# A change to a kernel

A Trainium2 kernel in raw Bass. Each change is traced through the code before it is run; then its result is given, and at the end why.

## The inputs

From the reference program:

~~~python
kernel_name = 'mk_xattn_ffn_d2_seqx_r8_2553f0'
~~~

The reference program's inputs, by name, type and shape:

~~~text
x: float32 [16, 64, 256]
ctx_512: float32 [16, 64, 64]
L0_ffn_router_w: float32 [8, 256]
L0_ffn_gate_w: float32 [8, 512, 256]
L0_ffn_up_w: float32 [8, 512, 256]
L0_ffn_down_w: float32 [8, 256, 512]
L1_xattn_Wq: float32 [2048, 256]
L1_xattn_w_kc_q: float32 [16, 128, 192]
L1_xattn_w_kc_kv: float32 [16, 128, 64]
L1_xattn_W_qr: float32 [16, 192, 64]
L1_xattn_W_kr: float32 [16, 64, 64]
L1_xattn_Wo: float32 [256, 2048]
L1_ffn_weight: float32 [256, 256]
L1_ffn_scale: float32 [256]
L1_ffn_expert_masks: float32 [32, 256, 256]
L1_ffn_router_w: float32 [32, 256]
~~~

## The kernel

This version passes the check below. Parts that the changes do not touch are left out, as marked.

~~~python
from contextlib import ExitStack
import numpy as np
import concourse.bass as bass
from concourse import mybir
F32, F32R, BF16, I32, U32 = mybir.dt.float32, mybir.dt.float32r, mybir.dt.bfloat16, mybir.dt.int32, mybir.dt.uint32
ALU, ACT, AX = mybir.AluOpType, mybir.ActivationFunctionType, mybir.AxisListType
P = 128
NT = 8
H = 256
S = 64
NPAIR = 16
NKV = 8
HD = 8
KVW = 2 * 2 * 4 * S
KV_TILE = KVW + 2 * NKV * 2 * (HD + 1)
EPS = 1e-5
MAGIC = 1.5 * 2.0 ** 23
NE = 8
# ... lines 19 to 21 left out
QMAX = 127.0
NE_D = 32
# ... lines 24 to 29 stand in the diff
QD = 192
NUNIT = 6
# ... lines 32 to 34 left out
SBUF_BASE, SBUF_END = 16512, 229344
C_IOTA, C_ROW, C_TILE, C_KCOS, C_KSIN, C_QCOS = 0, 128, 129, 137, 201, 265
C_W = C_QCOS + 3 * 2 * S
Q_SCALE = float(np.float32(1.0) / np.sqrt(np.float32(HD)))
class Chain:
    def __init__(self, eng, sem):
        self.eng, self.sem, self.base, self.n = eng, sem, 0, 0
# ... lines 42 to 47 left out
        self.base, self.n = self.start + i * per, 0
    def leave(self, trips, per):
        assert self.n == per, (self.n, per)
        self.base, self.n = self.start + trips * per, 0
class Routing:
    def __init__(self, sb, s, n_e, n_blk, choices):
        n = choices * NT
        self.n_e, self.n_blk, self.choices = n_e, n_blk, choices
        self.logits = sb(f"logits{s}", [P, NT, n_e])
        self.top = sb(f"top{s}", [P, NT, 8])
        self.top_i = sb(f"top_i{s}", [P, NT, 8], U32)
        self.top_f = sb(f"top_f{s}", [P, NT, choices])
        self.hot = sb(f"hot{s}", [P, choices, NT, n_e])
        self.hot_b = sb(f"hot_b{s}", [P, NT, n_e], BF16)
        self.base = sb(f"base{s}", [P, NT, n_e])
        self.counts = sb(f"counts{s}", [P, 3, n_e])
        self.counts_i = sb(f"counts_i{s}", [P, 2, n_e], I32)
        self.picked = sb(f"picked{s}", [P, NT, n_e])
        self.pos = sb(f"pos{s}", [P, 3, n])
        self.pos_i = sb(f"pos_i{s}", [P, n], I32)
        self.y_index = sb(f"y_index{s}", [P, n], U32)
        self.at_row = sb(f"at_row{s}", [P, n, P], BF16)
# ... lines 70 to 76 stand in the diff
        def sb(name, shape, dt=F32):
            n = int(np.prod(shape[1:])) * (2 if dt == BF16 else 4)
            at = place[0]
            place[0] = (at + n + 31) // 32 * 32
            places[name] = at
            return nc.alloc_sbuf_tensor_at(name, shape, dt, offset=at)
        def over(name, base, shape, dt):
            return nc.alloc_sbuf_tensor_at(name, shape, dt, offset=places[base])
        def sem(name):
            return ctx.enter_context(nc.semaphore(name))
        bank = [ctx.enter_context(nc.psum_tensor(f"bank{i}", [P, 512], F32)) for i in range(8)]
        X = sb("X", [P, NT, H])
        ctx_sb = sb("ctx_sb", [P, 3 * NT, S])
        ctxn, ctx2 = ctx_sb[:, 0:NT], ctx_sb[:, NT:]
        cst = sb("cst", [P, C_W])
        ident = sb("ident", [P, P], BF16)
        stats = sb("stats", [P, NT, 6])
        mv = sb("mv", [P, NT, 2])
        var = sb("var", [P, NT])
        half_bits = sb("half_bits", [P, NT], I32)
        rstd = sb("rstd", [P, NT])
        root_tmp = sb("root_tmp", [P, 2, NT])
        identf = sb("identf", [P, P])
        ones = sb("ones", [P, P])
        ones_b = sb("ones_b", [P, P], BF16)
        before = sb("before", [P, P], BF16)
# ... lines 103 to 108 stand in the diff
        kvr2 = sb("kvr2", [P, 2 * NT, S])
        kvrT = sb("kvrT", [P, NT * P])
# ... lines 111 to 116 left out
        w_mean = sb("w_mean", [P, NE, 3])
        W = sb("W", [P, NE, 3, 4 * H], BF16)
# ... lines 119 to 125 stand in the diff
        below2 = sb("below2", [P, NBLK, NE])
        block_w = sb("block_w", [P, 2, NBLK])
# ... lines 128 to 146 left out
        place[0] = a_place
        place[0] = a_place
# ... lines 149 to 159 left out
        place[0] = SBUF_END - 2 * 4 * NT * H
        XN = sb("XN", [P, NT, H])
        XNT = sb("XNT", [P, 2, NT * P])
        place[0] = b_place
        f_all = [sb(f"f_all{i}", [P, F_W]) for i in range(2)]
        f_rot = [sb(f"f_rot{i}", [S, R_W]) for i in range(2)]
# ... lines 166 to 212 stand in the diff
        x_loaded = [sem(f"x_loaded{i}") for i in range(NT // 2)]
        kv_loaded = [sem(f"kv_loaded{t}") for t in range(NT)]
# ... lines 215 to 228 left out
        XN_ready, XN_turned, XNT_ready, logits_ready = sem("XN_ready"), sem("XN_turned"), sem("XNT_ready"), sem("logits_ready")
        xs_ready, xq_ready, xrow_ready, xrow_stored = sem("xs_ready"), sem("xq_ready"), sem("xrow_ready"), sem("xrow_stored")
        gap_ready, gate_exp, hot_ready, counted = sem("gap_ready"), sem("gate_exp"), sem("hot_ready"), sem("counted")
        spots_ready, owner_summed, owner_ready = sem("spots_ready"), sem("owner_summed"), sem("owner_ready")
# ... lines 233 to 243 left out
        V_ready, V_done, M_ready, M_done = (sem(n) for n in ("V_ready", "V_done", "M_ready", "M_done"))
        q_ready, roped_ready, keyed, qrT_ready = (sem(n) for n in ("q_ready", "roped_ready", "keyed", "qrT_ready"))
# ... lines 246 to 257 stand in the diff
            return a[:, bass.ds(t, 1), :].rearrange("p a d -> p (a d)")
        def inverse_root(dve, link, lo=0, hi=NT):
            y, v, (a, b) = rstd[:, lo:hi], var[:, lo:hi], (root_tmp[:, i, lo:hi] for i in range(2))
            link(dve.tensor_scalar(half_bits[:, lo:hi], v.bitcast(I32), 1, None, ALU.arith_shift_right))
            link(dve.tensor_scalar(y.bitcast(I32), half_bits[:, lo:hi], -1.0, float(0x5F3759DF), ALU.mult, ALU.add))
            for _ in range(3):
                link(dve.tensor_tensor(a, y, y, ALU.mult))
                link(dve.scalar_tensor_tensor(b, a, -0.5, v, ALU.mult, ALU.mult))
                link(dve.scalar_tensor_tensor(y, b, 1.5, y, ALU.add, ALU.mult))
        def positions(dve, link, R, start, nth, B):
            n = R.choices * NT
            link(dve.tensor_tensor(R.base[:], R.base[:], start[:, None, :].to_broadcast([P, NT, R.n_e]), ALU.add))
            for k in range(R.choices):
                link(dve.tensor_tensor(R.picked[:], R.hot[:, k], R.base[:], ALU.mult))
                link(dve.tensor_reduce(R.pos[:, 0, k * NT:(k + 1) * NT], R.picked[:], AX.X, ALU.add))
            pos, lo, blk = (R.pos[:, i, :] for i in range(3))
            link(dve.tensor_copy(R.pos_i[:], pos))
            link(dve.tensor_scalar(R.pos_i[:], R.pos_i[:], 7, None, ALU.arith_shift_right))
            link(dve.tensor_copy(blk, R.pos_i[:]))
            link(dve.scalar_tensor_tensor(lo, blk, -float(P), pos, ALU.mult, ALU.add))
            link(dve.tensor_copy(R.y_index[:], pos))
            link(dve.tensor_tensor(R.of_block[:, 0], blk[:, :, None].to_broadcast([P, n, R.n_blk]),
                                   cst[:, None, C_IOTA:C_IOTA + R.n_blk].to_broadcast([P, n, R.n_blk]), ALU.is_equal))
            for k in range(R.choices):
                c = slice(k * NT, (k + 1) * NT)
                dve.tensor_tensor(R.of_block[:, 1, c], R.of_block[:, 0, c],
                                  cst[:, C_TILE:C_TILE + NT, None].to_broadcast([P, NT, R.n_blk]), ALU.mult)
            dve.tensor_scalar(R.of_block[:, 2], R.of_block[:, 0], cst[:, C_ROW:C_ROW + 1], None, ALU.mult)
            dve.tensor_tensor(R.at_row[:], lo[:, :, None].to_broadcast([P, n, P]),
# ... lines 287 to 302 stand in the diff
            for c in range(n):
                for part in (1, 2):
                    mm = pe.matmul(B[:, 0:R.n_blk], R.at_row[:, c, :], R.of_block[:, part, c, :],
                                   start=c == 0 and part == 1, stop=c == n - 1 and part == 2)
            mm.then_inc(owner_summed, 1)
        def best(dve, link, R):
            for t in range(NT):
                ins = dve.max(R.top[:, t, :], R.logits[:, t, :])
            link(ins)
            for t in range(NT):
                ins = dve.max_index(R.top_i[:, t, :], R.top[:, t, :], R.logits[:, t, :])
            link(ins)
        def mark(dve, link, R):
            link(dve.tensor_copy(R.top_f[:], R.top_i[:, :, 0:R.choices]))
            for k in range(R.choices):
                link(dve.tensor_tensor(R.hot[:, k], R.top_f[:, :, k:k + 1].to_broadcast([P, NT, R.n_e]),
                                       cst[:, None, C_IOTA:C_IOTA + R.n_e].to_broadcast([P, NT, R.n_e]), ALU.is_equal))
        @block.sync
        def _(sp):
# ... lines 322 to 344 left out
            def load_fold(u):
                sp.dma_start(f_all[u % 2][:], fold_in[u]).then_inc(f_loaded[u % 2], 16)
                sp.dma_start(f_rot[u % 2][:], rot_in[u]).then_inc(f_loaded[u % 2], 16)
            sp.wait_ge(raw_used, NE)
            for par in range(2):
                load_fold(par)
            sp.wait_ge(xrow_ready, 1)
            sp.dma_start(x_rows.rearrange("(t p) d -> p t d", p=P), xrow[:].bitcast(U32)).then_inc(xrow_stored, 16)
            for par in range(2):
                sp.sem_inc(y_stored[par], 16)
            with sp.Fori(0, NBLK // 2) as i:
                for par in range(2):
# ... lines 357 to 379 stand in the diff
            link(pool.memset(identf[:], 0.0))
            pool.affine_select(out=identf[:], in_=identf[:], compare_op=ALU.not_equal, fill=1.0, base=0,
                               pattern=[[-1, P]], channel_multiplier=1).then_inc(consts_built, 1)
            pool.memset(ones[:], 1.0).then_inc(consts_built, 1)
# ... lines 384 to 386 left out
            pool.memset(ones_b[:], 1.0).then_inc(bconsts_built, 1)
# ... lines 388 to 409 left out
            pool.wait_ge(owner_ready, 1)
            for j in range(NBLK):
# ... lines 412 to 414 left out
                pool.indirect_dma_start(out=xg[j % 4][:].bitcast(U32), out_offset=None, in_=x_rows,
                                        in_offset=bass.IndirectOffsetOnAxis(ap=RB.owner[:, j:j + 1], axis=0)).then_inc(gathered[j % 4], 16)
            for par in range(2):
                pool.wait_ge(y_stored[par], 16 * (NBLK // 2) + 16)
            for t in range(NT):
                for k in range(2):
# ... lines 421 to 435 stand in the diff
            pe.wait_ge(consts_built, 3)
            def keys(t, kvl, bb, kvhalf):
                at = (bb * 2 + kvhalf) * 4 * S
                return kv[32 * kvl:32 * kvl + 32, t, at:at + 4 * S]
            def values(t, bb, head):
                at = KVW + (bb * NKV + head) * 2 * (HD + 1)
# ... lines 442 to 535 left out
            for h in range(NT // 2):
# ... lines 537 to 540 left out
                mm.then_inc(XN_turned, 1)
            pe.wait_ge(r_ready, 1)
            for t in range(NT):
                pe.wait_ge(XNT_ready, t // 2 + 1)
                for k in range(2):
                    mm = pe.matmul(bank[3][:, 64 + t * NE:64 + (t + 1) * NE], XNT[:, k, t * P:(t + 1) * P], rT[:, k, :],
# ... lines 547 to 553 stand in the diff
            pe.sem_inc(h_turned, 2)
            def turn_rows(j, q, r):
# ... lines 556 to 714 left out
            rotated(NU - 1, 1)
            turn_probs(NU - 2)
# ... lines 717 to 792 stand in the diff
                return pe.value_load(pair_ei[0:1, bass.ds(g, 1)], min_val=0, max_val=(1 << E_BITS * PACK) - 1)
            with pe.Fori(0, NPAIR_D // 8) as i:
                packs = [experts_of(8 // PACK * i + g) for g in range(8 // PACK)]
                for r in range(8):
                    e = (packs[r // PACK] >> (E_BITS * (r % PACK))) & (NE_D - 1)
                    j = 8 * i + r
                    pe.wait_ge(pT_ready, j + 1)
# ... lines 800 to 806 stand in the diff
            def queries(t):
                act.wait_ge(q_turned, t + 1)
                act.activation(qT[t % 2][:].rearrange("p k n -> p (k n)"), bank[7][:, 0:2 * P], ACT.Copy).then_inc(qT_ready, 1)
            def exp(t, kvl):
# ... lines 811 to 813 left out
                act.activation(pnat[kvl][:], bank[kvl][:], ACT.Exp).then_inc(probs_ready, 1)
# ... lines 815 to 957 left out
            probs(NU - 2)
            contexts(NU - 2)
# ... lines 960 to 976 stand in the diff
            act.wait_ge(pairs_ready, 1)
            act.wait_ge(dgT_ready, NT)
            def blocks_of(g):
                return act.value_load(pair_bi[0:1, bass.ds(g, 1)], min_val=0, max_val=(1 << B_BITS * PACK) - 1)
            with act.Fori(0, NPAIR_D // 8) as i:
                packs = [blocks_of(8 // PACK * i + g) for g in range(8 // PACK)]
                for r in range(8):
                    b = (packs[r // PACK] >> (B_BITS * (r % PACK))) & (NT - 1)
                    act.wait_ge(z_ready, 8 * i + r + 1)
                    act.activation(pT_d[r % 4][:], dgT[:, bass.ds(b, 1), :].rearrange("p a n -> p (a n)"), ACT.Copy).then_inc(pT_ready, 1)
        @block.vector
        def _(dve):
# ... lines 989 to 991 left out
            def statistics(tiles):
                for t in tiles:
                    ins = dve.bn_stats(stats[:, t, :], X[:, t, :])
                link(ins)
# ... lines 996 to 1093 left out
            def normalise():
                aggregate()
                for t in range(NT):
                    ins = dve.tensor_scalar(XN[:, t, :], X[:, t, :], mv[:, t, 0:1], rstd[:, t:t + 1], ALU.subtract, ALU.mult)
                ins.then_inc(XN_ready, 1)
# ... lines 1099 to 1205 left out
            for t in range(NT):
                dve.wait_ge(y_back[t], 32)
                link(dve.scalar_tensor_tensor(X[:, t, :], yg[:, t, 0, :], gate[:, 0, t:t + 1], X[:, t, :], ALU.mult, ALU.add))
                dve.scalar_tensor_tensor(X[:, t, :], yg[:, t, 1, :], gate[:, 1, t:t + 1], X[:, t, :],
                                         ALU.mult, ALU.add).then_inc(x2_ready, 1)
# ... lines 1211 to 1213 left out
            for h in range(NT // 2):
                dve.wait_ge(XNT_ready, NT // 2 + h + 1)
                dve.tensor_tensor(XNT_lo[:, :, 2 * h * P:2 * (h + 1) * P], bank[h][:].rearrange("p (k n) -> p k n", k=2),
                                  XNT_hi[:, :, 2 * h * P:2 * (h + 1) * P].bitcast(F32), ALU.subtract).then_inc(XNT_split, 1)
# ... lines 1218 to 1223 stand in the diff
                less_max(u - 1, 0)
                rope(u, 4)
# ... lines 1226 to 1235 left out
            pair(NU - 1)
            for h in range(2):
# ... lines 1238 to 1292 stand in the diff
            link(dve.tensor_tensor(col(6), col(4), col(3), ALU.subtract))
            link(dve.scalar_tensor_tensor(col(6), col(6), 1.0, col(5), ALU.add, ALU.mult))
            dve.sem_inc(ecol_ready, 1)
# ... lines 1296 to 1298 left out
            dve.wait_ge(ecol_summed, 2)
# ... lines 1300 to 1305 left out
            dve.scalar_tensor_tensor(pair_hot[:, 1, :], iota[0:NE_D], col(8), pair_hot[:, 0, :], ALU.is_lt, ALU.mult).then_inc(ecol_ready, 1)
            dve.wait_ge(ecol_summed, 3)
# ... lines 1308 to 1331 stand in the diff
                packs = [blocks_of(8 // PACK * i + g) for g in range(8 // PACK)]
# ... lines 1333 to 1339 stand in the diff
def constants():
    c = np.zeros((P, C_W), np.float32)
# ... lines 1342 to 1365 left out
    return np.repeat(one, S, axis=1).view(np.float32)
def context_rows(c):
    c = np.asarray(c)
    rows = c.reshape(NT, P, S).transpose(1, 0, 2)
    per_half = np.tile(c.transpose(1, 0, 2), (2, 1, 1))
    return np.concatenate([rows, per_half], axis=1).reshape(P, 3 * NT * S)
# ... lines 1372 to 1381 left out
def expert_weights(gate_w, up_w, down_w):
# ... lines 1383 to 1388 stand in the diff
def rotation_weights(w_qr, w_kr):
    qr = np.asarray(w_qr).reshape(NU, 2, 2, QD // 2, S).transpose(0, 4, 1, 2, 3)
    both = np.stack([qr, qr[:, :, :, ::-1]], axis=2).reshape(NU, S, 4 * QD)
    return np.concatenate([both, np.asarray(w_kr).reshape(NU, P, S).transpose(0, 2, 1)], axis=2)
LAYOUTS = {
# ... lines 1394 to 1400 stand in the diff
    from concourse.bass_utils import run_bass_kernel_spmd
# ... lines 1402 to 1408 stand in the diff
    arrays, args = {}, []
    for name, shape in LAYOUTS.items():
# ... lines 1411 to 1417 left out
~~~

## The check

Each version is built for the chip and then run in the instruction-level simulator with its race detector on. The run must end, and the outputs must be finite and agree with the reference within bounds. A version can fail by a data race, a semaphore race, a deadlock, NaN or inf, wrong values, a read of memory that it has not written, or a refusal by the build. The simulator fills memory that was never written with NaN and refuses most reads of bytes that still belong to an earlier tile.

## Change 1, to the kernel above

~~~diff
--- before.py
+++ after.py
@@ -24,6 +24,9 @@
 PACK = 4
 E_BITS, B_BITS = 5, 3
 NPAIR_D = 40
+PAY = 2 * H + 1
+MASKS_EARLY = ((17, 20), (20, 23), (23, 26), (26, 29), (29, 32))
+MASKS_LATE = ((0, 4), (4, 8), (8, 12), (12, 17))
 NH = 16
 NU = NH // 2
 KD = 128
@@ -70,7 +73,7 @@
         self.of_block = sb(f"of_block{s}", [P, 3, n, n_blk], BF16)
         self.owner = sb(f"owner{s}", [P, n_blk], U32)
 def build(nc, x, ctx_in, cst_in, sel_in, kv_in, router_w, ffn_w, fold_in, rot_in,
-          weight, scale, masks, router_d, out):
+          weight_t, scale, masks_t, router_dt, out):
     with ExitStack() as ctx:
         places = {}
         place = [SBUF_BASE]
@@ -103,6 +106,7 @@
         before_e = sb("before_e", [NE_D, NE_D])
         row_max = sb("row_max", [P, 4, NT])
         mask_m = sb("mask_m", [P, 2 * P])
+        gate = sb("gate", [P, 2, NT])
         kvr_place = place[0]
         kvr = sb("kvr", [P, NT, 2, S])
         rot = sb("rot", [P, 2 * NT, S])
@@ -119,7 +123,6 @@
         r_raw = sb("r_raw", [NE, H])
         rT = sb("rT", [P, 2, NE])
         RB = Routing(sb, "_b", NE, NBLK, 2)
-        gate = sb("gate", [P, 2, NT])
         below = sb("below", [P, NBLK, NE])
         block_e = sb("block_e", [P, NBLK])
         block_ei = sb("block_ei", [P, NBLK], U32)
@@ -166,47 +169,68 @@
         def fold_part(i, lo, n):
             return f_all[i][:, lo:lo + 2 * n].rearrange("p (h n) -> p h n", h=2)
         f_wq, f_kcq, f_wo, f_kv = ([fold_part(i, lo, n) for i in range(2)] for lo, n in ((0, H), (2 * H, QD), (2 * H + 2 * QD, H), (4 * H + 2 * QD, S)))
-        AW_lo = [sb(f"AW_lo{i}", [P, 2, 2 * QD], F32R) for i in range(2)]
-        MW = [sb(f"MW{i}", [P, 2, 2 * P]) for i in range(2)]
-        roped = [sb(f"roped{i}", [P, 2, 512]) for i in range(NUNIT)]
+        VW = sb("VW", [P, NU, H])
+        ctxT = sb("ctxT", [P, NU, NT * P])
         XNT_hi = sb("XNT_hi", [P, 2, NT * P], F32R)
         XNT_lo = over("XNT_lo", "XNT", [P, 2, NT * P], F32R)
         qrT = sb("qrT", [P, NT * P])
         prob = sb("prob", [P, NT, 2, S])
         probT = sb("probT", [P, NT * P])
         s_stat = sb("s_stat", [P, 2, 3, NT])
+        WE = sb("WE", [P, NE_D, 2 * H])
+        WE_k = WE[:].rearrange("p e (k o) -> p e k o", k=2)
         c_last, place[0] = place[0], kvr_place
         AW_hi = [sb(f"AW_hi{i}", [P, 2, 2 * QD], F32R) for i in range(2)]
+        place[0] = places["WE"]
+        AW_lo = [sb(f"AW_lo{i}", [P, 2, 2 * QD], F32R) for i in range(2)]
+        MW = [sb(f"MW{i}", [P, 2, 2 * P]) for i in range(2)]
+        roped = [sb(f"roped{i}", [P, 2, 512]) for i in range(NUNIT)]
+        assert place[0] <= places["WE"] + MASKS_EARLY[0][0] * 2 * H * 4
         place[0] = c_last
-        VW = sb("VW", [P, NU, H])
-        ctxT = sb("ctxT", [P, NU, NT * P])
-        c_end = place[0]
+        w_raw = sb("w_raw", [P, 2, H])
+        wT = sb("wT", [P, 2 * H])
+        o_scale = sb("o_scale", [P, H])
+        rdT = sb("rdT", [P, 2, NE_D])
+        rd_c = sb("rd_c", [P, 2, NE_D])
+        xT = [sb(f"xT{i}", [P, 2 * P]) for i in range(2)]
+        pair_v = sb("pair_v", [NE_D, 4, P])
+        pT_d = [sb(f"pT_d{i}", [P, 2 * P]) for i in range(2)]
+        assert place[0] <= SBUF_END - 2 * 4 * NT * H
         place[0] = b_place
-        WE = sb("WE", [P, NE_D, 2, H])
-        assert place[0] <= c_last
-        RD = Routing(sb, "_d", NE_D, NT, 1)
-        l_exp = sb("l_exp", [P, NT, NE_D])
-        top_w = sb("top_w", [P, 2, NT])
+        pay = sb("pay", [P, NT, PAY])
+        assert place[0] <= places["VW"]
+        place[0] = places["VW"]
+        dg = sb("dg", [P, NT, PAY])
+        assert place[0] <= places["XNT_hi"]
+        place[0] = places["XN"]
+        l_d = sb("l_d", [P, NT, NE_D])
+        top_d = sb("top_d", [P, NT, 8])
+        top_i_d = sb("top_i_d", [P, NT, 8], U32)
+        hot_d = sb("hot_d", [P, NT, NE_D], BF16)
+        base_d = sb("base_d", [P, NT, NE_D])
+        picked_d = sb("picked_d", [P, NT, NE_D])
+        counts_d = sb("counts_d", [P, 3, NE_D])
+        slot_d = sb("slot_d", [P, NT])
+        slot_u = sb("slot_u", [P, NT], U32)
         ecol = sb("ecol", [NE_D, 10])
         ecol_i = sb("ecol_i", [NE_D, 2], I32)
         pair_hot = sb("pair_hot", [NE_D, 2, NPAIR_D])
-        pair_v = sb("pair_v", [NE_D, 4, P])
         pairs = sb("pairs", [P, 8, NPAIR_D])
         packed = sb("packed", [P, 2, NPAIR_D // PACK])
         pair_ei = sb("pair_ei", [P, NPAIR_D // PACK], U32)
         pair_bi = sb("pair_bi", [P, NPAIR_D // PACK], U32)
-        dg = sb("dg", [P, NT, 2 * H])
+        less_mean = sb("less_mean", [P, NT])
+        less_top = sb("less_top", [P, NT])
+        l_sum = sb("l_sum", [P, NT])
+        top_w = sb("top_w", [P, NT])
+        row_scale = sb("row_scale", [P, 2, NT])
+        l_exp = sb("l_exp", [P, NT, NE_D])
+        assert place[0] <= places["XNT"]
+        place[0] = places["XNT"]
         dgT = sb("dgT", [P, NT, 2 * P])
-        pT_d = [sb(f"pT_d{i}", [P, 2 * P]) for i in range(4)]
-        place[0] = max(place[0], c_end)
-        m_raw = [sb(f"m_raw{i}", [P, 4, 2, H]) for i in range(4)]
-        w_raw = sb("w_raw", [P, 2, H])
-        wT = sb("wT", [P, 2, H])
-        rdT = sb("rdT", [P, 2, NE_D])
-        o_scale = sb("o_scale", [P, 2])
-        rd_raw = sb("rd_raw", [NE_D, H])
-        assert place[0] <= SBUF_END - 2 * 4 * NT * H
-        n_rows = nc.dram_tensor("n_rows", (NT * P, 2 * H), F32).ap()
+        pT_d += xT
+        assert place[0] <= SBUF_END
+        x_sorted = nc.dram_tensor("x_sorted", (NT * P, PAY), F32).ap()
         x_rows = nc.dram_tensor("x_rows", (NT * P, XROW // 2), U32).ap()
         y_rows = nc.dram_tensor("y_rows", (NBLK * P, H), F32).ap()
         ctx_loaded, cst_loaded, out_stored = sem("ctx_loaded"), sem("cst_loaded"), sem("out_stored")
@@ -246,12 +270,15 @@
         s_ready, s_less, s_exp, prob_ready = (sem(n) for n in ("s_ready", "s_less", "s_exp", "prob_ready"))
         prob_turned, probT_ready, c_ready, ctxT_ready = (sem(n) for n in ("prob_turned", "probT_ready", "c_ready", "ctxT_ready"))
         o_ready, x3_ready, pe_waited = sem("o_ready"), sem("x3_ready"), sem("pe_waited")
-        m_loaded = [sem(f"m_loaded{i}") for i in range(4)]
-        d_loaded, w_scaled_d, w_turned_d, rdT_ready = (sem(n) for n in ("d_loaded", "w_scaled_d", "w_turned_d", "rdT_ready"))
-        m_turned, WE_ready, n_stored, less_ready, l_exp_ready = (sem(n) for n in ("m_turned", "WE_ready", "n_stored", "less_ready", "l_exp_ready"))
-        top_w_ready, XW_ready, pairs_ready, ecol_ready, ecol_summed = (
-            sem(n) for n in ("top_w_ready", "XW_ready", "pairs_ready", "ecol_ready", "ecol_summed"))
-        d_gathered = [sem(f"d_gathered{i}") for i in range(NT)]
+        m_loaded = [sem(f"m_loaded{i}") for i in range(3)]
+        d_loaded, wT_ready, WE_ready = (sem(n) for n in ("d_loaded", "wT_ready", "WE_ready"))
+        rd_summed, rd_ready, x3_turned, xT_ready = (sem(n) for n in ("rd_summed", "rd_ready", "x3_turned", "xT_ready"))
+        l_ready, l_copied, hot_d_ready, counted_d = (sem(n) for n in ("l_ready", "l_copied", "hot_d_ready", "counted_d"))
+        slots_ready, scales_ready, XN_d_ready, l_summed, top_w_ready = (
+            sem(n) for n in ("slots_ready", "scales_ready", "XN_d_ready", "l_summed", "top_w_ready"))
+        pairs_ready, ecol_ready, ecol_summed = (sem(n) for n in ("pairs_ready", "ecol_ready", "ecol_summed"))
+        sorted_stored = sem("sorted_stored")
+        dg_loaded = [sem(f"dg_loaded{i}") for i in range(2)]
         dg_turned, dgT_ready, pT_ready, z_ready, z_added = (sem(n) for n in ("dg_turned", "dgT_ready", "pT_ready", "z_ready", "z_added"))
         block = ctx.enter_context(nc.Block())
         def row(a, t):
@@ -287,16 +314,16 @@
                               cst[:, None, C_IOTA:C_IOTA + P].to_broadcast([P, n, P]), ALU.is_equal).then_inc(spots_ready, 1)
             dve.wait_ge(owner_summed, nth)
             dve.tensor_copy(R.owner[:], B[:, 0:R.n_blk]).then_inc(owner_ready, 1)
-        def count(pe, R, B):
-            hot = R.hot_b[:].rearrange("p t e -> p (t e)")
-            n = NT * R.n_e
+        def count(pe, hot_of, n_e, B, done):
+            hot = hot_of[:].rearrange("p t e -> p (t e)")
+            n = NT * n_e
             for back in range(NT):
-                pe.matmul(B[:, back * R.n_e:n], (ones_b if back else before)[:], hot[:, 0:n - back * R.n_e],
+                pe.matmul(B[:, back * n_e:n], (ones_b if back else before)[:], hot[:, 0:n - back * n_e],
                           start=back == 0, stop=back == NT - 1, skip_group_check=True)
             for t in range(NT):
-                mm = pe.matmul(B[:, n:n + R.n_e], ones_b[:], hot[:, t * R.n_e:(t + 1) * R.n_e],
+                mm = pe.matmul(B[:, n:n + n_e], ones_b[:], hot[:, t * n_e:(t + 1) * n_e],
                                start=t == 0, stop=t == NT - 1, skip_group_check=True)
-            mm.then_inc(counted, 1)
+            mm.then_inc(done, 1)
         def sort(pe, R, B, nth):
             pe.wait_ge(spots_ready, nth)
             n = R.choices * NT
@@ -357,23 +384,21 @@
                     sp.wait_ge(y_copied, 2 * i + par + 2)
                     sp.dma_start(y_rows[bass.ds((2 * i + par) * P, P), :], y[par][:]).then_inc(y_stored[par], 16)
             sp.wait_ge(x2_ready, NT)
-            for c, (dst, src) in enumerate(((w_raw, weight.rearrange("(c p) i -> p c i", p=P)), (o_scale, scale), (rd_raw, router_d))):
-                sp.dma_start(dst[:], src).then_inc(d_loaded, 16)
+            for dst, src in ((w_raw[:].rearrange("p k o -> p (k o)"), weight_t), (o_scale[:], scale), (rdT[:].rearrange("p k e -> p (k e)"), router_dt)):
+                sp.dma_start(dst, src).then_inc(d_loaded, 16)
+            def load_masks(part, lo, hi):
+                sp.dma_start(WE[:, lo:hi], masks_t[lo:hi].rearrange("e p n -> p e n")).then_inc(m_loaded[part], 16)
             for u in range(2, NU):
                 sp.wait_ge(M_ready, u - 1)
                 load_fold(u)
-            def load_masks(g):
-                sp.dma_start(m_raw[g % 4][:], masks[4 * g:4 * g + 4].rearrange("e (c p) i -> p e c i", p=P)).then_inc(m_loaded[g % 4], 16)
-            for g in range(4):
-                load_masks(g)
-            for g in range(4, 8):
-                sp.wait_ge(m_turned, 4 * (g - 3) + 4)
-                load_masks(g)
-            rows = n_rows.rearrange("(t p) d -> p t d", p=P)
-            sp.wait_ge(x3_ready, NT)
-            sp.dma_start(rows[:, :, H:], X[:]).then_inc(n_stored, 16)
-            sp.wait_ge(XW_ready, NT)
-            sp.dma_start(rows[:, :, 0:H], XN[:]).then_inc(n_stored, 16)
+                if u - 2 < len(MASKS_EARLY):
+                    load_masks(0, *MASKS_EARLY[u - 2])
+            sp.wait_ge(keyed, 2 * NU + 2)
+            for n, (lo, hi) in enumerate(MASKS_LATE):
+                load_masks(1 + n // 2, lo, hi)
+            sp.wait_ge(sorted_stored, 16 * NT)
+            for g in range(2):
+                sp.dma_start(dg[:, 4 * g:4 * g + 4, :], x_sorted.rearrange("(b p) d -> p b d", p=P)[:, 4 * g:4 * g + 4, :]).then_inc(dg_loaded[g], 16)
         @block.gpsimd
         def _(pool):
             link = Chain(pool, pool_chain)
@@ -421,15 +446,23 @@
                     c = k * NT + t
                     pool.indirect_dma_start(out=yg[:, t, k, :], out_offset=None, in_=y_rows,
                                             in_offset=bass.IndirectOffsetOnAxis(ap=RB.y_index[:, c:c + 1], axis=0)).then_inc(y_back[t], 16)
-            pool.wait_ge(n_stored, 32)
-            pool.wait_ge(owner_ready, 2)
+            pool.wait_ge(wT_ready, 1)
+            for n, (lo, hi) in enumerate(MASKS_EARLY + MASKS_LATE):
+                late = n - len(MASKS_EARLY)
+                if late < 0:
+                    pool.wait_ge(m_loaded[0], 16 * len(MASKS_EARLY))
+                else:
+                    pool.wait_ge(m_loaded[1 + late // 2], 32)
+                pool.tensor_tensor(WE[:, lo:hi], WE[:, lo:hi], wT[:, None, :].to_broadcast([P, hi - lo, 2 * H]), ALU.mult).then_inc(WE_ready, 1)
+            pool.wait_ge(slots_ready, 1)
+            for t in range(NT):
+                pool.wait_ge(XN_d_ready, t + 1)
+                pool.indirect_dma_start(out=x_sorted, out_offset=bass.IndirectOffsetOnAxis(ap=slot_u[:, t:t + 1], axis=0),
+                                        in_=pay[:, t, :], in_offset=None).then_inc(sorted_stored, 16)
             for b in range(NT):
-                pool.indirect_dma_start(out=dg[:, b, :], out_offset=None, in_=n_rows,
-                                        in_offset=bass.IndirectOffsetOnAxis(ap=RD.owner[:, b:b + 1], axis=0)).then_inc(d_gathered[b], 16)
-            pool.wait_ge(z_added, NPAIR_D + 4)
-            for b in range(NT):
-                pool.indirect_dma_start(out=out, out_offset=bass.IndirectOffsetOnAxis(ap=RD.owner[:, b:b + 1], axis=0),
-                                        in_=dg[:, b, H:], in_offset=None).then_inc(out_stored, 16)
+                pool.wait_ge(z_added, (b + NE_D if b < NT - 1 else NPAIR_D) + 4)
+                pool.indirect_dma_start(out=out, out_offset=bass.IndirectOffsetOnAxis(ap=dg[:, b, 2 * H:].bitcast(U32), axis=0),
+                                        in_=dg[:, b, H:2 * H], in_offset=None).then_inc(out_stored, 16)
             pool.wait_ge(out_stored, 16 * NT)
         @block.tensor
         def _(pe):
@@ -547,7 +580,7 @@
                                    start=k == 0, stop=k == 1)
             mm.then_inc(logits_ready, 1)
             pe.wait_ge(hot_ready, 1)
-            count(pe, RB, bank[4])
+            count(pe, RB.hot_b, NE, bank[4], counted)
             sort(pe, RB, bank[5], 1)
             pe.wait_ge(block_e_ready, 1)
             pe.wait_ge(owner_ready, 1)
@@ -717,76 +750,68 @@
             pe.wait_ge(s_less, 2 * (NU - 1) + 4)
             scores(NU - 1, last=True)
             contexts(NU - 2)
+            def project_out(t, lo, hi):
+                if t >= 4:
+                    pe.wait_ge(x3_ready, t - 3)
+                for u in range(lo, hi):
+                    mm = pe.matmul(bank[t % 4][:, 0:H], ctxT[:, u, t * P:(t + 1) * P], VW[:, u, :], start=u == 0, stop=u == NU - 1)
+                if hi == NU:
+                    mm.then_inc(o_ready, 1)
+            def turn_x3(t):
+                pe.wait_ge(x3_ready, t + 1)
+                if t >= 2:
+                    pe.wait_ge(xT_ready, t - 1)
+                for k in range(2):
+                    mm = pe.transpose(bank[4 + t % 2][:, k * P:(k + 1) * P], pay[:, t, H + k * P:H + (k + 1) * P], identf[:])
+                mm.then_inc(x3_turned, 1)
+            def route(t):
+                pe.wait_ge(xT_ready, t + 1)
+                pe.wait_ge(rd_ready, 1)
+                if t >= 2:
+                    pe.wait_ge(l_copied, t - 1)
+                for k in range(2):
+                    mm = pe.matmul(bank[6 + t % 2][:, 0:NE_D], xT[t % 2][:, k * P:(k + 1) * P], rd_c[:, k, :], start=k == 0, stop=k == 1)
+                mm.then_inc(l_ready, 1)
+            pe.wait_ge(ctxT_ready, 2 * NU - 2)
+            project_out(0, 0, NU - 2)
+            project_out(1, 0, NU - 2)
             turn_probs(NU - 1)
+            project_out(2, 0, NU - 2)
             contexts(NU - 1)
+            project_out(3, 0, NU - 2)
             pe.wait_ge(ctxT_ready, 2 * NU + 2)
-            pe.wait_ge(w_scaled_d, 1)
-            for c in range(2):
-                for k in range(2):
-                    mm = pe.transpose(bank[4][:, k * H + c * P:k * H + (c + 1) * P], w_raw[:, c, k * P:(k + 1) * P], identf[:])
+            pe.wait_ge(d_loaded, 48)
             for k in range(2):
-                mm = pe.transpose(bank[5][:, k * NE_D:(k + 1) * NE_D], rd_raw[:, k * P:(k + 1) * P], identf[0:NE_D, 0:NE_D])
-            mm.then_inc(w_turned_d, 1)
-            pe.sem_inc(m_turned, 4)
-            pe.wait_ge(rdT_ready, 1)
-            def turn_masks(e, slot, rounds):
-                pe.wait_ge(m_loaded[slot // 4], 16 * rounds)
-                pe.wait_ge(WE_ready, e + 1)
-                for c in range(2):
-                    for k in range(2):
-                        mm = pe.transpose(bank[4 + slot % 4][:, k * H + c * P:k * H + (c + 1) * P],
-                                          m_raw[slot // 4][:, slot % 4, c, k * P:(k + 1) * P], identf[:])
-                mm.then_inc(m_turned, 1)
-            for t in range(NT):
-                for u in range(NU):
-                    mm = pe.matmul(bank[t // 2][:, (t % 2) * H:(t % 2 + 1) * H], ctxT[:, u, t * P:(t + 1) * P], VW[:, u, :],
-                                   start=u == 0, stop=u == NU - 1)
-                if t % 2:
-                    mm.then_inc(o_ready, 1)
-                for e in (2 * t, 2 * t + 1):
-                    turn_masks(e, e, 1)
-            for e in range(4):
-                turn_masks(16 + e, e, 2)
-            pe.wait_ge(XN_ready, 3)
-            for h in range(NT // 2):
-                for k in range(2):
-                    for t in range(2):
-                        mm = pe.transpose(bank[h][:, (2 * k + t) * P:(2 * k + t + 1) * P],
-                                          XN[:, 2 * h + t, k * P:(k + 1) * P], identf[:])
-                mm.then_inc(XN_turned, 1)
-            for e in range(4, 8):
-                turn_masks(16 + e, e, 2)
-            for t in range(NT):
-                pe.wait_ge(XNT_ready, NT + t // 2 + 1)
-                for k in range(2):
-                    mm = pe.matmul(bank[0][:, t * NE_D:(t + 1) * NE_D], XNT[:, k, t * P:(t + 1) * P], rdT[:, k, :],
-                                   start=k == 0, stop=k == 1)
-            mm.then_inc(logits_ready, 1)
-            pe.wait_ge(hot_ready, 2)
-            for t in range(NT):
-                pe.matmul(bank[3][0:NE_D, 0:1], RD.hot_b[:, t, :], ones_b[:, 0:1], start=t == 0, stop=t == NT - 1)
-            count(pe, RD, bank[1])
+                mm = pe.matmul(bank[7][:, 0:NE_D], ones[:], rdT[:, k, :], start=k == 0, stop=k == 1)
+            mm.then_inc(rd_summed, 1)
+            for t in range(NT):
+                project_out(t, NU - 2 if t < 4 else 0, NU)
+                if t >= 1:
+                    turn_x3(t - 1)
+                if t >= 2:
+                    route(t - 2)
+            turn_x3(NT - 1)
+            route(NT - 2)
+            route(NT - 1)
+            pe.wait_ge(hot_d_ready, 1)
+            for t in range(NT):
+                pe.matmul(bank[3][0:NE_D, 0:1], hot_d[:, t, :], ones_b[:, 0:1], start=t == 0, stop=t == NT - 1)
+            count(pe, hot_d, NE_D, bank[7], counted_d)
             for i in range(2):
-                if i:
-                    sort(pe, RD, bank[2], 2)
                 pe.wait_ge(ecol_ready, i + 1)
                 pe.matmul(bank[3][0:NE_D, i + 1:i + 2], before_e[:], ecol[:, 6 * i:6 * i + 1], start=True, stop=True).then_inc(ecol_summed, 1)
             pe.wait_ge(ecol_ready, 3)
             for v in range(4):
                 mm = pe.matmul(bank[3][:, 64 + v * NPAIR_D:64 + (v + 1) * NPAIR_D], pair_v[:, v, :], pair_hot[:, 1, :], start=True, stop=True)
             mm.then_inc(ecol_summed, 1)
-            for e in range(8, 16):
-                turn_masks(16 + e, e, 2)
-                if e == 11:
-                    pe.wait_ge(owner_ready, 2)
-                    for b in range(NT):
-                        pe.wait_ge(d_gathered[b], 16)
-                        if b >= 2:
-                            pe.wait_ge(dgT_ready, b - 1)
-                        for k in range(2):
-                            mm = pe.transpose(bank[b % 2][:, k * P:(k + 1) * P], dg[:, b, k * P:(k + 1) * P], identf[:])
-                        mm.then_inc(dg_turned, 1)
-            pe.wait_ge(WE_ready, NE_D + 4)
+            for b in range(NT):
+                pe.wait_ge(dg_loaded[b // 4], 16)
+                if b >= 2:
+                    pe.wait_ge(dgT_ready, b - 1)
+                for k in range(2):
+                    mm = pe.transpose(bank[b % 2][:, k * P:(k + 1) * P], dg[:, b, k * P:(k + 1) * P], identf[:])
+                mm.then_inc(dg_turned, 1)
+            pe.wait_ge(WE_ready, len(MASKS_EARLY) + len(MASKS_LATE))
             pe.wait_ge(pairs_ready, 1)
             pe.sem_inc(z_ready, 4)
             def experts_of(g):
@@ -800,7 +825,7 @@
                     pe.wait_ge(z_added, j + 1)
                     for k in range(2):
                         mm = pe.matmul(bank[4 + r % 4][:, 0:H], pT_d[r % 4][:, k * P:(k + 1) * P],
-                                       WE[:, bass.ds(e, 1), k, :].rearrange("p a o -> p (a o)"), start=k == 0, stop=k == 1)
+                                       WE_k[:, bass.ds(e, 1), k, :].rearrange("p a o -> p (a o)"), start=k == 0, stop=k == 1)
                     mm.then_inc(z_ready, 1)
         @block.scalar
         def _(act):
@@ -960,17 +985,26 @@
             exps(NU - 1)
             probs(NU - 1)
             contexts(NU - 1)
-            act.wait_ge(w_turned_d, 1)
-            act.activation(rdT[:].rearrange("p k e -> p (k e)"), bank[5][:, 0:2 * NE_D], ACT.Copy).then_inc(rdT_ready, 1)
-            for h in range(NT // 2):
-                act.wait_ge(XN_turned, NT + h + 1)
-                act.activation(XNT[:, :, 2 * h * P:2 * (h + 1) * P], bank[h][:].rearrange("p (k n) -> p k n", k=2),
-                               ACT.Copy).then_inc(XNT_ready, 1)
-            act.wait_ge(less_ready, 1)
-            act.activation(l_exp[:], l_exp[:], ACT.Exp).then_inc(l_exp_ready, 1)
-            act.wait_ge(top_w_ready, 1)
-            for t in range(NT):
-                act.activation(XN[:, t, :], XN[:, t, :], ACT.Copy, scale=top_w[:, 1, t:t + 1]).then_inc(XW_ready, 1)
+            def copy_logits(t):
+                act.wait_ge(l_ready, t + 1)
+                act.activation(l_d[:, t, :], bank[6 + t % 2][:, 0:NE_D], ACT.Copy).then_inc(l_copied, 1)
+            for t in range(NT):
+                act.wait_ge(x3_turned, t + 1)
+                if t >= 2:
+                    act.wait_ge(l_ready, t - 1)
+                act.activation(xT[t % 2][:], bank[4 + t % 2][:, 0:2 * P], ACT.Copy).then_inc(xT_ready, 1)
+                if t >= 1:
+                    copy_logits(t - 1)
+            copy_logits(NT - 1)
+            for batch, tiles in enumerate((range(6), range(6, NT))):
+                act.wait_ge(scales_ready, batch + 1)
+                for t in tiles:
+                    act.activation(l_exp[:, t, :], l_d[:, t, :], ACT.Exp, scale=rstd[:, t:t + 1], bias=less_top[:, t:t + 1],
+                                   accum_out=l_sum[:, t:t + 1]).then_inc(l_summed, 1)
+                act.wait_ge(top_w_ready, batch + 1)
+                for t in tiles:
+                    act.activation(pay[:, t, 0:H], pay[:, t, H:2 * H], ACT.Identity, scale=row_scale[:, 0, t:t + 1],
+                                   bias=row_scale[:, 1, t:t + 1]).then_inc(XN_d_ready, 1)
             for b in range(NT):
                 act.wait_ge(dg_turned, b + 1)
                 act.activation(dgT[:, b, :], bank[b % 2][:, 0:2 * P], ACT.Copy).then_inc(dgT_ready, 1)
@@ -1218,6 +1252,12 @@
             for n in range(NUNIT):
                 rope(0, n)
             fold(1, 1)
+            dve.wait_ge(d_loaded, 48)
+            link(dve.tensor_scalar(w_raw[:], w_raw[:], 2.0, MAGIC, ALU.mult, ALU.add))
+            link(dve.tensor_scalar(w_raw[:], w_raw[:], MAGIC, 1.0, ALU.subtract, ALU.min))
+            link(dve.tensor_scalar(w_raw[:], w_raw[:], -1.0, None, ALU.max))
+            dve.tensor_tensor(wT[:].rearrange("p (k o) -> p k o", k=2), w_raw[:], o_scale[:, None, :].to_broadcast([P, 2, H]),
+                              ALU.mult).then_inc(wT_ready, 1)
             def pair(u):
                 for n in range(4):
                     rope(u, n)
@@ -1238,55 +1278,61 @@
                 less_max(NU - 1, h)
             for h in range(2):
                 by_sum(NU - 1, h)
-            dve.wait_ge(d_loaded, 48)
-            link(dve.tensor_scalar(w_raw[:], w_raw[:], 2.0, MAGIC, ALU.mult, ALU.add))
-            link(dve.tensor_scalar(w_raw[:], w_raw[:], MAGIC, 1.0, ALU.subtract, ALU.min))
-            link(dve.tensor_scalar(w_raw[:], w_raw[:], -1.0, None, ALU.max))
-            dve.tensor_tensor(w_raw[:], w_raw[:], o_scale[:, :, None].to_broadcast([P, 2, H]), ALU.mult).then_inc(w_scaled_d, 1)
-            dve.wait_ge(w_turned_d, 1)
-            link(dve.tensor_copy(wT[:].rearrange("p k o -> p (k o)"), bank[4][:]))
-            dve.sem_inc(WE_ready, 4)
-            def mask(e, r):
-                dve.wait_ge(m_turned, e + 5)
-                dve.tensor_tensor(WE[:, bass.ds(e, 1)].rearrange("p a k o -> p (a k o)"), bank[4 + r][:],
-                                  wT[:].rearrange("p k o -> p (k o)"), ALU.mult).then_inc(WE_ready, 1)
-            for h in range(NT // 2):
-                for r in range(2):
-                    mask(4 * h + r, r)
-                dve.wait_ge(o_ready, h + 1)
-                for t in range(2):
-                    dve.tensor_tensor(X[:, 2 * h + t, :], X[:, 2 * h + t, :], bank[h][:, t * H:(t + 1) * H], ALU.add).then_inc(x3_ready, 1)
-                dve.wait_ge(x3_ready, 2 * h + 2)
-                statistics((2 * h, 2 * h + 1))
-                for r in range(2, 4):
-                    mask(4 * h + r, r)
-            normalise()
-            for e in range(8):
-                mask(NE_D // 2 + e, e % 4)
-            dve.wait_ge(logits_ready, 2)
-            link(dve.tensor_copy(RD.logits[:].rearrange("p t e -> p (t e)"), bank[0][:, 0:NT * NE_D]))
-            best(dve, link, RD)
-            dve.tensor_tensor(l_exp[:], RD.logits[:], RD.top[:, :, 0:1].to_broadcast([P, NT, NE_D]), ALU.subtract).then_inc(less_ready, 1)
-            mark(dve, link, RD)
-            dve.tensor_copy(RD.hot_b[:], RD.hot[:, 0]).then_inc(hot_ready, 1)
-            dve.wait_ge(l_exp_ready, 1)
-            link(dve.tensor_reduce(top_w[:, 0, :], l_exp[:], AX.X, ALU.add))
-            dve.reciprocal(top_w[:, 1, :], top_w[:, 0, :]).then_inc(top_w_ready, 1)
-            dve.wait_ge(counted, 2)
+            dve.wait_ge(M_ready, NU)
+            dve.tensor_scalar(pay[:, :, 2 * H].bitcast(U32), cst[:, C_TILE:C_TILE + NT], cst[:, C_ROW:C_ROW + 1], None, ALU.add)
+            dve.wait_ge(rd_summed, 1)
+            dve.scalar_tensor_tensor(rd_c[:], bank[7][:, None, 0:NE_D].to_broadcast([P, 2, NE_D]), -1.0 / H, rdT[:],
+                                     ALU.mult, ALU.add).then_inc(rd_ready, 1)
+            def best_d(t):
+                dve.wait_ge(l_copied, t + 1)
+                link(dve.max(top_d[:, t, :], l_d[:, t, :]))
+                return dve.max_index(top_i_d[:, t, :], top_d[:, t, :], l_d[:, t, :])
+            def scales(lo, hi):
+                for t in range(lo, hi):
+                    ins = dve.bn_aggr(mv[:, t, :], stats[:, t, :])
+                link(ins)
+                link(dve.tensor_scalar(var[:, lo:hi], mv[:, lo:hi, 1], EPS, None, ALU.add))
+                inverse_root(dve, link, lo, hi)
+                dve.scalar_tensor_tensor(less_mean[:, lo:hi], mv[:, lo:hi, 0], -1.0, rstd[:, lo:hi], ALU.mult, ALU.mult)
+                dve.scalar_tensor_tensor(less_top[:, lo:hi], top_d[:, lo:hi, 0], -1.0, rstd[:, lo:hi], ALU.mult, ALU.mult).then_inc(scales_ready, 1)
+            def weights(lo, hi):
+                dve.wait_ge(l_summed, hi)
+                link(dve.reciprocal(top_w[:, lo:hi], l_sum[:, lo:hi]))
+                dve.tensor_tensor(row_scale[:, 0, lo:hi], rstd[:, lo:hi], top_w[:, lo:hi], ALU.mult)
+                dve.tensor_tensor(row_scale[:, 1, lo:hi], less_mean[:, lo:hi], top_w[:, lo:hi], ALU.mult).then_inc(top_w_ready, 1)
             def col(n, m=1):
                 return ecol[:, n:n + m]
+            for t in range(NT):
+                dve.wait_ge(o_ready, t + 1)
+                dve.tensor_tensor(pay[:, t, H:2 * H], X[:, t, :], bank[t % 4][:, 0:H], ALU.add).then_inc(x3_ready, 1)
+                dve.wait_ge(x3_ready, t + 1)
+                dve.bn_stats(stats[:, t, :], pay[:, t, H:2 * H])
+                if t >= 2:
+                    link(best_d(t - 2))
+            scales(0, 6)
+            best_d(NT - 2)
+            link(best_d(NT - 1))
+            dve.tensor_tensor(hot_d[:], top_i_d[:, :, 0:1].to_broadcast([P, NT, NE_D]),
+                              cst[:, None, C_IOTA:C_IOTA + NE_D].to_broadcast([P, NT, NE_D]), ALU.is_equal).then_inc(hot_d_ready, 1)
+            dve.wait_ge(counted_d, 1)
+            n_tok, end, start = (counts_d[:, i, :] for i in range(3))
             dve.tensor_copy(col(0), bank[3][0:NE_D, 0:1]).then_inc(ecol_ready, 1)
-            link(dve.tensor_copy(RD.base[:].rearrange("p t e -> p (t e)"), bank[1][:, 0:NT * NE_D]))
-            n_tok, end, start = (RD.counts[:, i, :] for i in range(3))
-            link(dve.tensor_copy(n_tok, bank[1][:, NT * NE_D:NT * NE_D + NE_D]))
+            link(dve.tensor_copy(n_tok, bank[7][:, NT * NE_D:NT * NE_D + NE_D]))
             link(dve.tensor_tensor_scan(end, ones[:, 0:NE_D], n_tok, 0.0, ALU.mult, ALU.add))
             link(dve.tensor_tensor(start, end, n_tok, ALU.subtract))
-            positions(dve, link, RD, start, 2, bank[2])
+            link(dve.tensor_tensor(base_d[:], bank[7][:, 0:NT * NE_D].rearrange("p (t e) -> p t e", e=NE_D),
+                                   start[:, None, :].to_broadcast([P, NT, NE_D]), ALU.add))
+            link(dve.tensor_tensor(picked_d[:], hot_d[:], base_d[:], ALU.mult))
+            link(dve.tensor_reduce(slot_d[:], picked_d[:], AX.X, ALU.add))
+            dve.tensor_copy(slot_u[:], slot_d[:]).then_inc(slots_ready, 1)
+            weights(0, 6)
+            scales(6, NT)
             dve.wait_ge(ecol_summed, 1)
             link(dve.tensor_copy(col(1), bank[3][0:NE_D, 1:2]))
             link(dve.tensor_tensor(col(2), col(1), col(0), ALU.add))
             link(dve.tensor_copy(ecol_i[:, 0:1], col(1)))
             link(dve.tensor_scalar(ecol_i[:, 1:2], col(2), -1.0, None, ALU.add))
+            weights(6, NT)
             link(dve.tensor_scalar(ecol_i[:], ecol_i[:], 7, None, ALU.arith_shift_right))
             link(dve.tensor_copy(col(3, 2), ecol_i[:]))
             link(dve.tensor_scalar(col(5), col(0), 1.0, None, ALU.min))
@@ -1308,24 +1354,22 @@
             link(dve.tensor_copy(pairs[:, 0:4, :].rearrange("p v j -> p (v j)"), bank[3][:, 64:64 + 4 * NPAIR_D]))
             blk, lo, hi, expert, row_p, mask_lo, mask_d, block = (pairs[:, i, :] for i in range(8))
             link(dve.tensor_tensor(blk, blk, iota, ALU.add))
+            link(dve.tensor_scalar(block, blk, 0.0, float(NT - 1), ALU.max, ALU.min))
+            for half, (value, bits, out_i) in enumerate(((expert, E_BITS, pair_ei), (block, B_BITS, pair_bi))):
+                of = value.rearrange("p (g r) -> p g r", r=PACK)
+                total = of[:, :, 0]
+                for r in range(1, PACK):
+                    into = packed[:, half, :] if r < PACK - 1 else out_i[:]
+                    link(dve.scalar_tensor_tensor(into, of[:, :, r], float(1 << bits * r), total, ALU.mult, ALU.add))
+                    total = into
+            dve.sem_inc(pairs_ready, 1)
             link(dve.tensor_scalar(row_p, blk, float(P), cst[:, C_ROW:C_ROW + 1], ALU.mult, ALU.add))
             link(dve.tensor_tensor(mask_lo, row_p, lo, ALU.is_ge))
             link(dve.tensor_tensor(mask_d, row_p, hi, ALU.is_lt))
             link(dve.tensor_tensor(mask_d, mask_d, mask_lo, ALU.mult))
-            link(dve.tensor_scalar(block, blk, 0.0, float(NT - 1), ALU.max, ALU.min))
-            for half, (value, bits, out) in enumerate(((expert, E_BITS, pair_ei), (block, B_BITS, pair_bi))):
-                of = value.rearrange("p (g r) -> p g r", r=PACK)
-                total = of[:, :, 0]
-                for r in range(1, PACK):
-                    into = packed[:, half, :] if r < PACK - 1 else out[:]
-                    link(dve.scalar_tensor_tensor(into, of[:, :, r], float(1 << bits * r), total, ALU.mult, ALU.add))
-                    total = into
-            dve.sem_inc(pairs_ready, 1)
-            for e in range(3 * NE_D // 4, NE_D):
-                mask(e, e % 4)
             dve.sem_inc(z_added, 4)
-            for b in range(NT):
-                dve.wait_ge(d_gathered[b], 16)
+            for g in range(2):
+                dve.wait_ge(dg_loaded[g], 16)
             def blocks_of(g):
                 return dve.value_load(pair_bi[0:1, bass.ds(g, 1)], min_val=0, max_val=(1 << B_BITS * PACK) - 1)
             with dve.Fori(0, NPAIR_D // 8) as i:
@@ -1333,7 +1377,7 @@
                 for r in range(8):
                     b = (packs[r // PACK] >> (B_BITS * (r % PACK))) & (NT - 1)
                     j = 8 * i + r
-                    at = dg[:, bass.ds(b, 1), H:].rearrange("p a o -> p (a o)")
+                    at = dg[:, bass.ds(b, 1), H:2 * H].rearrange("p a o -> p (a o)")
                     dve.wait_ge(z_ready, j + 5)
                     dve.wait_ge(z_added, j + 4)
                     dve.scalar_tensor_tensor(at, bank[4 + r % 4][:, 0:H], mask_d[:, bass.ds(j, 1)], at, ALU.mult, ALU.add).then_inc(z_added, 1)
@@ -1383,6 +1427,11 @@
     parts = [np.asarray(w).reshape(NE, n, -1, P).transpose(0, 3, 2, 1).reshape(NE, P, 4 * H)
              for w, n in ((gate_w, FF), (up_w, FF), (down_w, H))]
     return np.stack(parts, axis=2)
+def rows_by_input(w):
+    w = np.asarray(w)
+    n = w.shape[-2]
+    w = np.moveaxis(w.reshape(w.shape[:-1] + (2, P)), (-1, -2), (-3, -2))
+    return w.reshape(w.shape[:-3] + (P, 2 * n))
 def fold_weights(wq, w_kc_q, w_kc_kv, wo):
     by_head = (np.asarray(wq).reshape(NH, KD, H), np.asarray(w_kc_q), np.asarray(wo).reshape(H, NH, KD).transpose(1, 2, 0), np.asarray(w_kc_kv))
     return np.concatenate([w.reshape(NU, 2, KD, -1).transpose(0, 2, 1, 3).reshape(NU, KD, -1) for w in by_head], axis=2)
@@ -1394,7 +1443,7 @@
     "x": (NT * P, H), "ctx_512": (P, 3 * NT * S), "constants": (P, C_W), "selector": (96, 1024), "keys_values": (NT, P, KV_TILE),
     "L0_ffn_router_w": (NE, H), "L0_ffn_w": (NE, P, 12 * H),
     "L1_xattn_fold": (NU, P, F_W), "L1_xattn_rot": (NU, S, R_W),
-    "L1_ffn_weight": (H, H), "L1_ffn_scale": (P, 2), "L1_ffn_expert_masks": (NE_D, H, H), "L1_ffn_router_w": (NE_D, H),
+    "L1_ffn_weight": (P, 2 * H), "L1_ffn_scale": (P, H), "L1_ffn_expert_masks": (NE_D, P, 2 * H), "L1_ffn_router_w": (P, 2 * NE_D),
 }
 def kernel(**inputs):
     import concourse.bacc as bacc
@@ -1402,7 +1451,9 @@
     inputs = dict(inputs, constants=constants(), selector=selector(), keys_values=keys_and_values(inputs["ctx_512"]))
     inputs["ctx_512"] = context_rows(inputs["ctx_512"])
     inputs["L0_ffn_w"] = expert_weights(*(inputs[f"L0_ffn_{n}_w"] for n in ("gate", "up", "down")))
-    inputs["L1_ffn_scale"] = np.asarray(inputs["L1_ffn_scale"]).reshape(2, P).T
+    inputs["L1_ffn_scale"] = np.tile(np.asarray(inputs["L1_ffn_scale"]).reshape(1, H), (P, 1))
+    for name in ("L1_ffn_weight", "L1_ffn_expert_masks", "L1_ffn_router_w"):
+        inputs[name] = rows_by_input(inputs[name])
     inputs["L1_xattn_fold"] = fold_weights(*(inputs[f"L1_xattn_{n}"] for n in ("Wq", "w_kc_q", "w_kc_kv", "Wo")))
     inputs["L1_xattn_rot"] = rotation_weights(inputs["L1_xattn_W_qr"], inputs["L1_xattn_W_kr"])
     nc = bacc.Bacc("TRN2", target_bir_lowering=False, num_devices=1)
~~~

### Trace

1. Hunks in order.
   - Constants: PAY = 513 and the mask ranges.
   - Signature: weight_t, masks_t, router_dt.
   - Memory: gate moves to the fixed area. VW and ctxT come right after f_rot. AW_lo, MW and roped move under WE. pay lies over f_all/f_rot, dg over VW/ctxT, the layer-1 router buffers over XN, dgT over XNT. pT_d becomes two own tiles plus xT.
   - Semaphores: new set. count takes hot_of, n_e, done.
   - SP: d loads, early and late masks, two dg loads.
   - Pool: nine WE products, eight scatters into x_sorted, eight scatters out.
   - PE: split projection on banks 0-3, turns on 4/5, logits on 6/7, counting on 7 and 3.
   - ACT: xT, logits, exp, scaled rows.
   - DVE: wT early, then x3, slots, pairs.
   - Host: rows_by_input and a tiled scale.

2. Space under WE. AW_lo is 2 x 3072, MW 2 x 2048, roped 6 x 4096: 34816 bytes. The limit is 17·512·4 = 34816, so the `<=` assert holds exactly, and early masks 17..31 lie past roped.

3. Space over XN. l_d 1024, top_d 256, top_i_d 256, hot_d 512, base_d 1024, picked_d 1024, counts_d 384, slots 64, ecol 64, ecol_i 32, pair_hot 320, pairs 1280, packed 96, pair_ei and pair_bi 128, four small ones 128, row_scale 64, l_exp 1024: 7680 of 8192. dgT is 8192 in XNT's 8192. pay is 16416 in 19456 bytes of f_all/f_rot. dg is 16416 against 40960.

4. Total. From b_place: 19456 + 40960 + 8192 + 12288 + 192 + 65536 + 11776 = 158400. The limit is 212960, so b_place may be at most 54560. The printed fixed buffers up to kvrT end at 53408. b_place is set in lines left out, so this assert cannot be closed from the page.

5. Is pay written while f_all or f_rot is still read? `load_fold(u)` overwrites slot u % 2 after `M_ready, u - 1`, so M_ready n already stands for the first n units' reads being over. `dve.wait_ge(M_ready, NU)` precedes the index write and all x3 writes. Closed.

6. Are late masks loaded over live roped? SP waits `keyed, 2 * NU + 2` = 18. The increments of keyed are left out; the form matches ctxT_ready 2·NU + 2, offset by 2. Nothing printed contradicts it. Whether VW or MW of unit 0 is written while a layer-0 buffer at the new address lives also rests on unseen lines; moving gate out shows only that this region is reused.

7. Early projection. `ctxT_ready, 2 * NU - 2` = 14; with the offset, six units, and project_out covers u = 0..5. The rest follows after 18. Banks 0-3 stay open across turn_probs(7) and contexts(7), whose banks are left out. A `start` there in the same bank would clear bits, as the Trainium skill's PSUM page states; the page does not show one.

8. PE/ACT/DVE loop. t=0: project, o_ready 1; DVE writes pay, x3_ready 1. t=1: project, turn_x3(0) to bank 4; ACT fills xT[0]. t=2: o_ready 3 is issued before turn_x3(1) and route(0), so DVE's wait for o_ready 3 is met; best_d(0) waits l_copied 1, made after xT(1). t=4: bank 0 waits x3_ready 1. t=7: bank 3 waits x3_ready 4. ACT's xT[t % 2] waits l_ready t-1, so route(t-2) has read it. route(t) waits l_copied t-1. No cycle. Bank 7 is free for route(1) through `rd_ready`.

9. Same-engine reads on DVE and ACT. bn_stats follows `x3_ready, t + 1`. stats[7] is followed by a linked best_d(5) before use. ACT's Exp reads its own l_d after scales_ready 1, which follows l_copied 6; batch two follows l_copied 8. less_mean lies ahead of the increment on less_top, and weights waits l_summed. Closed.

10. Values. rd_c = rdT − sum/H, so logits are the centred product; rstd scales them and less_top = −top·rstd gives exp(0) at the winner. row_scale is rstd·w and −mean·rstd·w, giving the normalised row times w. rows_by_input moves (o, k, p) to (p, k, o), matching WE_k and the old transposes; o_scale broadcasts over k, per output column. The index word is tile base plus row, converted to U32.

11. Scatter and reload. slot_u is exclusive count plus expert start, unique over 1024 rows. All eight scatters give 128 = `16 * NT` before either dg load. Those scatters follow XN_d_ready, so ctxT and VW reads under dg are over. m_loaded[1] and [2] each get two loads and are waited at 32; m_loaded[0] at 80. All are full totals, as the skill's DMA page requires.

12. Does the early output leave unfinished sums? Pairs run in expert order with blocks nondecreasing; pairs with block ≤ b number at most (b+1) + 31 = b + 32. With the offset 4 the wait is b + 36: 36 for b=0, 42 for b=6, 44 for b=7. Unused pairs have blk = j ≥ 8 and clamp to 7, which waits for all 44. Closed.

13. Expert loop. z_added starts at 4: PE waits j+1, so bank use j−4 is added. ACT waits z_ready j+1, so pT_d of j−4 is read. xT as pT_d[2] and [3] was last read by route, long before dgT_ready. DVE's bank 7 reads precede pairs_ready, which PE awaits before z matmuls.

14. Counting. count writes bank 7 columns 0..287 after hot_d_ready, with all logits copied. Bank 3 column 0 is copied before the ecol_ready 1 that lets column 1 start. Pool reads only SBUF, and ACT uses Identity with pointer bias. Legal.

15. Weighing. No printed line fails. The open places are b_place, the banks of contexts(7) and the early writes at moved addresses. The riskiest new access is the early output scatter, closed by `b + NE_D if b < NT - 1 else NPAIR_D`. The forecast is a pass.

Verdict before the run: it passes the check (chance of passing: 75 in 100).

### Result

The version passed the check. It also gave the right result on a Trainium2 chip.

## Why change 1 passed

A near version failed with a data race:

~~~text
RaceCondition: Single-core race (core 0)
WRITE(dg_192) without proper synchronization with prior op READ(dg_192) that updates out_stored to 128, but this WRITE only waited on out_stored >= 0. The prior op is SDMA packets on SWDGE queue 0 (qPoolDynamic) engines 0,1,2,3,4,5,6,7,8,9,10,11,12,13,14,15 (#55 on engine 0).
Prior Instruction I-619 :  PL DMACopy out=[dt.float32@out_0_dram_set:[[256, 1024], [1, 256]]] in=[dt.float32@dg_192_set+3847:[[4104, 128], [1, 256]], dt.uint32@dg_192_set+4103:[[4104, 128], [1, 1]], R[Pool_last_index_617]] queue=qPoolDynamic mode=Copy oob_is_err=True cce_op=AluOpType.bypass single_packet=False ant_dge_precooked=False  update:S[out_stored]+=16
[cut]
~~~

From that version to this one:

~~~diff
--- before.py
+++ after.py
@@ -461,5 +461,5 @@
                                         in_=pay[:, t, :], in_offset=None).then_inc(sorted_stored, 16)
             for b in range(NT):
-                pool.wait_ge(z_added, b + NE_D + 4)
+                pool.wait_ge(z_added, (b + NE_D if b < NT - 1 else NPAIR_D) + 4)
                 pool.indirect_dma_start(out=out, out_offset=bass.IndirectOffsetOnAxis(ap=dg[:, b, 2 * H:].bitcast(U32), axis=0),
                                         in_=dg[:, b, H:2 * H], in_offset=None).then_inc(out_stored, 16)
~~~

The easiest place to break was the new output scatter, which reads a `dg` block while the expert loop is still adding into `dg`. The guard is `pool.wait_ge(z_added, (b + NE_D if b < NT - 1 else NPAIR_D) + 4)`.

From the code: `z_added` starts at 4 and rises once per pair. Pairs run in expert order with nondecreasing blocks, so at most b + 32 touch blocks up to b, and `b + NE_D + 4` covers them for b below 7. The loop nevertheless runs all 40 pairs, and `link(dve.tensor_scalar(block, blk, 0.0, float(NT - 1), ALU.max, ALU.min))` clamps unused pairs to block 7. A masked add is still a read and rewrite of that block, so block 7 is complete only at 44.

The near version waited 7 + 32 + 4 = 43 there, leaving the 40th pair unordered. Its message fits: the DMA reads at `dg_192_set+3847`, and 7·513 + 256 = 3847; the index is at 4103 = 7·513 + 512. Both are block 7. The later write waited only `out_stored >= 0`. The message does not print the writing instruction; it is likely the last pair's `dve.scalar_tensor_tensor` on `at`. The rewritten value is likely unchanged, its mask being zero, but the race rule asks for order, not for a differing value.

The trace in hindsight. Step 12 decided it: it counted b + 32 pairs, noted that unused pairs clamp to block 7, and gave thresholds 36, 42 and 44, which recount correctly. Recounted, one statement is false: step 7 says that banks 0-3 stay open across turn_probs(7) and contexts(7), but `project_out(2, 0, NU - 2)` comes after `turn_probs(NU - 1)` and `project_out(3, 0, NU - 2)` after `contexts(NU - 1)`, so only banks 0 and 1 span both and bank 3 spans neither. The slip overstates the risk and does not change the forecast. Steps 5, 6 and 7 leaned on left-out lines: the increments of `M_ready` and `keyed`, and the banks of `contexts`. Step 4 could not place `b_place`; its bound of 54560 recounts, and the build shows that the assert holds. The pass also shows no race or wrong value on this input from the late masks, moved buffers or early projection.

To carry over. When an output is sent out before an accumulation loop ends, count every iteration that can write that block, including padded ones clamped to the last index, not only those that change its value.
